# A change to a kernel

A Trainium2 kernel in raw Bass. Each change is traced through the code before it is run; then its result is given, and at the end why.

## The inputs

From the reference program:

~~~python
kernel_name = 'mk_seq_postln_d1_jaxref_r4_fa05a4'
~~~

The reference program's inputs, by name, type and shape:

~~~text
L0_attn_x: float32 [8, 1024, 256]
L0_attn_Wq: float32 [256, 256]
L0_attn_bq: float32 [256]
L0_attn_Wk: float32 [256, 256]
L0_attn_bk: float32 [256]
L0_attn_Wv: float32 [256, 256]
L0_attn_bv: float32 [256]
L0_attn_Wo: float32 [256, 256]
L0_attn_bo: float32 [256]
L0_ffn_router_w0: float32 [256, 32]
L0_ffn_wg0: float32 [32, 256, 128]
L0_ffn_wu0: float32 [32, 256, 128]
L0_ffn_wd0: float32 [32, 128, 256]
L0_ffn_router_w1: float32 [256, 32]
L0_ffn_wg1: float32 [32, 256, 128]
L0_ffn_wu1: float32 [32, 256, 128]
L0_ffn_wd1: float32 [32, 128, 256]
~~~

## The kernel

This version passes the check below. Parts that the changes do not touch are left out, as marked.

~~~python
import numpy as np
import math
import concourse.bass as bass
from concourse import mybir
from contextlib import ExitStack
F32, BF16, I32, U32 = mybir.dt.float32, mybir.dt.bfloat16, mybir.dt.int32, mybir.dt.uint32
F32R = mybir.dt.float32r
ALU, ACT, AX = mybir.AluOpType, mybir.ActivationFunctionType, mybir.AxisListType
P = 128
L, D, H, DH = 1024, 256, 16, 16
DC = D // P
G = 4
HALF = 512
# ... lines 14 to 16 left out
SPB = UPB * STEPS
# ... lines 18 to 20 left out
ROWS = NTERM * DH
# ... lines 22 to 27 left out
NSTK = 3
NBR, NAR, NPR = 3, 2, 3
# ... lines 30 to 33 left out
NE, HID, NG, TOPK = 32, 128, 2, 2
# ... lines 35 to 41 left out
def const_layout(nb):
    at, out = 0, {}
    for name, width in (("ident", P), ("iota", max(n_tiles(nb * L), nb * NE)), ("scan", KC), ("pid", 1), ("spots", TOPK)):
# ... lines 45 to 47 left out
SBUF_FROM, SBUF_TO = 16512, 229344
# ... lines 49 to 55 left out
def schedule(nb):
    b_jobs, a_jobs = {}, {}
    put = lambda jobs, t, *job: jobs.setdefault(t, []).append(job)
    for b in range(nb):
        start, end = SPB * b, SPB * (b + 1)
        for u in range(UPB):
            put(b_jobs, start + STEPS * u - 4, "M", UPB * b + u)
        for c, at in enumerate((start - 56, start - 24)):
# ... lines 64 to 70 left out
        at = chain_at(nb, b)
# ... lines 72 to 79 left out
def chain_at(nb, b):
    end = SPB * (b + 1)
    if b < nb - 2:
        at = dict(O=22, norm=30, scale=43, T=48, L=50, x1=48, top2=55, exp=67, route=68, choose=69, marks=72, R=76, ranks=77,
                  rank_sums=78, choices=84)
        rate = 1
    else:
        at = dict(O=22, norm=30, scale=40, T=42, L=43, x1=42, top2=45, exp=47, route=48, choose=48, marks=49, R=50, ranks=51,
                  rank_sums=52, choices=54, table=55, E=57)
        rate = 2
    return dict({name: end + t for name, t in at.items()}, rate=rate)
def list_at(nb, b, t):
    if b < nb - 3:
        return SPB * (b + 2) + 27 + LISTS * t, 1
    if b == nb - 3:
        return SPB * (b + 2) + 23 + LISTS * t // 2, 2
    return SPB * (b + 1) + 56 + t, 2
BLANK = 4
ROW = D + 1
NSET = 5
SPILL = 3 * P
LISTS = NG * TOPK
QUARTERS = 4
QUARTER = L // QUARTERS
HEADS, LONE_HEADS = (0, 2, 1, 3), (0, 1, 2, 3)
MAX_STEPS, NORM_STEPS, TOP_STEPS, ROUTE_STEPS, RANK_STEPS = 2, 2 * KC + 13, 2 * KC * NG + 2, 8, 11
SPLIT_STEPS = 8
SPILL_STEPS = 5
LAST_RANK_STEPS = 13
NXG, NXT, NY, NBK = 8, 3, 6, 4
# ... lines 110 to 117 stand in the diff
    return P + home(nb)
def list_rows(nb):
    return NE * region(nb) + 2 * SPILL
def scatter_rows(pool, source, g, kk, index, dram):
    return pool.indirect_dma_start(dram["rows"][g], bass.IndirectOffsetOnAxis(ap=index, axis=0), source, None)
def program(nc, nb, dram, cols, width):
    b_jobs, a_jobs = schedule(nb)
    n_steps = SPB * nb
    first = min(b_jobs)
    steps_end = n_steps + PV_LAG
    n_units = UPB * nb
    n_blank = NG * NE // BLANK
    heads_of = lambda t: HEADS if t + LEAD < n_steps else LONE_HEADS
    tokens = nb * L
    TT = nb * KC
    NT = n_tiles(tokens)
    N = NG * NT
    EARLY = n_early(tokens)
    b_no, a_no, nb_all, na_all = {}, {}, 0, 0
    for t in range(first, steps_end):
        if 0 <= t < n_steps:
            for j in heads_of(t):
# ... lines 140 to 150 left out
    with ExitStack() as ctx:
        ps = lambda name, shape: ctx.enter_context(nc.psum_tensor(name, shape, F32))
        sem = lambda name: ctx.enter_context(nc.semaphore(name))
        class Region:
            def __init__(self, at, end):
                self.at, self.end = at, end
            def tensor(self, name, shape, dt=F32):
                t = nc.alloc_sbuf_tensor_at(name + "_sb", shape, dt, offset=self.at)
                self.at += -(-math.prod(shape[1:]) * (2 if dt == BF16 else 4) // 32) * 32
                assert self.at <= self.end, (name, self.at, self.end)
                return t
        kept = Region(SBUF_FROM, SBUF_TO)
        sb = kept.tensor
        keep = {
            "rank": sb("rank", [P, TOPK, NG, 2 * KC]),
            "expert": sb("expert", [P, TOPK, NG, 2 * KC]),
# ... lines 167 to 174 left out
        WGU, WD, WE = NE * DC * 2 * HID, D, NE // WCHUNK
# ... lines 176 to 179 left out
        sb = w0.tensor
        x_t = sb("x_t", [P, DC, L])
        w_q, w_k, w_v = (sb(n, [P, DC, D]) for n in ("w_q", "w_k", "w_v"))
# ... lines 183 to 189 left out
        w_o = sb("w_o", [P, DC, D])
# ... lines 191 to 196 left out
        sb = w1.tensor
# ... lines 198 to 201 left out
        y = sb("y", [P, KC, D])
# ... lines 203 to 221 left out
        attn = Region(t_at, SBUF_TO)
        sb = attn.tensor
# ... lines 224 to 228 left out
        bo_row = sb("bo_row", [P, D])
# ... lines 230 to 236 left out
        x1_of = lambda b: x1_cols(parts[0][:, :, :].rearrange("p n l -> p (n l)") if b < nb - 2 else v_sb[b % 2][:, 0:KC * D])
        first_k_swapped = y[:, 0:L // D, :].rearrange("p t d -> p (t d)")
        swapped_of = lambda b, c, which: first_k_swapped if (b, c, which) == (0, 0, 1) else swapped_tile[:, :]
        ps_a = [ps(f"ps_a{i}", [P, 2, HALF]) for i in range(NAR)]
        ps_b = [ps(f"ps_b{i}", [P, HALF]) for i in range(NBR)]
        ps_o = ps("ps_o", [P, HALF])
# ... lines 243 to 264 left out
        scale_at = lambda b: last_use(b) + ADD_LAG + 5
        out_at = lambda b: scale_at(b) + KC // 2 + 1
        con = lambda name: consts[:, cols[name][0]:cols[name][0] + cols[name][1]]
# ... lines 268 to 334 left out
        def choose(pool, b):
# ... lines 336 to 344 left out
            for kk in range(TOPK):
                pool.tensor_copy(keep["expert"][:, kk, :, half], by(top_idx[:, :, kk])).then_inc(s_route, 1)
# ... lines 347 to 399 left out
        def attention_sync(sp):
# ... lines 401 to 407 left out
            def swap(b, c, which):
# ... lines 409 to 411 left out
                elif (b, c) != (0, 0):
# ... lines 413 to 484 left out
            def stage_in(b, t):
# ... lines 486 to 489 left out
                sp.dma_start(stage[t % 2][:, :, 0:D], dram["x1"][m * P:(m + 1) * P, :].unsqueeze(1).to_broadcast([P, TOPK, D])
# ... lines 491 to 498 left out
            def first_down(c):
                if c < 4:
                    sp.wait_ge(s_bfill, b_no[("S", STEPS * (n_units - 1) - 1, heads_of(STEPS * (n_units - 1) - 1)[-1])] + 1)
                elif c < 6:
# ... lines 503 to 547 left out
        def attention_gpsimd(pool):
# ... lines 549 to 561 left out
            for _, name, args in pool_order:
                if name == "split" and args == (0, 0):
                    pool.wait_ge(s_pool, SPLIT_STEPS)
                elif name == "split":
# ... lines 566 to 569 left out
                elif name == "bias_y":
                    b, = args
                    pool.wait_ge(s_y, FIRST_Y + 16 * (b + 1))
                    pool.tensor_tensor(y[:, :, :], y[:, :, :], bo_row[:, :].unsqueeze(1).to_broadcast([P, KC, D]),
                                       ALU.add).then_inc(s_pool, 1)
                elif name == "norm_o":
                    norm_o(pool, *args)
                elif name == "choose":
                    choose(pool, *args)
                elif name == "rank_sums":
                    rank_sums(pool, *args)
                elif name == "list":
# ... lines 582 to 588 left out
                    pool.tensor_copy(rows[:, :, D:ROW].bitcast(I32), keep["place"][:, :, m:m + 1]).then_inc(s_marked, 1)
# ... lines 590 to 594 left out
        def attention_scalar(act):
# ... lines 596 to 600 left out
            def arrived():
                filled[0] += 1
                act.wait_ge(s_bfill, filled[0])
                return ps_b[(filled[0] - 1) % NBR]
# ... lines 605 to 610 left out
            def values(b, i):
# ... lines 612 to 614 left out
                act.activation(v_sb[b % 2][:, i * H * VW:(i + 1) * H * VW].rearrange("p (h d) -> p h d", d=VW)[:, :, 0:DH],
                               src[:, 0:D].rearrange("p (h d) -> p h d", d=DH), ACT.Copy).then_inc(s_bdrain, 1)
            def columns(b, i):
# ... lines 618 to 622 left out
                act.activation(x1_of(b)[:, 2 * i:2 * i + 2, :, :], src[:, :].rearrange("p (a b c) -> p a b c", a=2, b=DC),
                               ACT.Copy).then_inc(s_bdrain, 1)
            def maxima_rows(u):
# ... lines 626 to 628 left out
                act.activation(max_rows[:, :], src[0:G * KC * NPART, 0:P], ACT.Copy).then_inc(s_bdrain, 1)
            for t in range(first, steps_end):
# ... lines 631 to 640 left out
                if 0 <= n < n_steps and n % KC == KC - 1:
# ... lines 642 to 645 left out
                    act.activation(o_raw[:, done % 2, :], ps_o[:, :], ACT.Copy).then_inc(s_ocp, 1)
                for name, *args in b_jobs.get(t, []):
                    if name in ("Q", "K"):
                        features("QK".index(name), *args)
                    elif name == "V":
                        values(*args)
                    elif name == "T":
# ... lines 653 to 666 left out
        def attention_tensor(pe):
            b_next, a_next = [0], [0]
            def b_tile():
# ... lines 670 to 673 left out
                return ps_b[n % NBR]
            def a_tile():
# ... lines 676 to 679 left out
                return ps_a[n % NAR]
            def features(which, b, c, q):
# ... lines 682 to 684 left out
                for dc in range(DC):
                    ins = pe.matmul(out[:, 0:QUARTER], w[:, dc, c * P:(c + 1) * P], x_t[:, dc, q * QUARTER:(q + 1) * QUARTER],
                                    start=dc == 0, stop=dc == DC - 1)
                ins.then_inc(s_bfill, 1)
            def values(b, i):
# ... lines 690 to 693 left out
                for dc in range(DC):
                    ins = pe.matmul(out[:, 0:D], x_t[:, dc, i * P:(i + 1) * P], w_v[:, dc, :],
                                    start=dc == 0, stop=dc == DC - 1)
                ins.then_inc(s_bfill, 1)
            def columns(b, i):
                out = b_tile()
                pe.wait_ge(s_scaled, KC * (b + 1))
                for a in range(2):
                    for dc in range(DC):
                        at = (a * DC + dc) * P
                        ins = pe.transpose(out[:, at:at + P], y[:, 2 * i + a, dc * P:(dc + 1) * P], con("ident"))
                ins.then_inc(s_bfill, 1)
            def maxima_rows(u):
# ... lines 707 to 710 left out
                pe.transpose(out[0:G * KC * NPART, 0:P], max_parts[:, :, :, :].rearrange("p s i n -> p (s i n)"),
                             con("ident")).then_inc(s_bfill, 1)
            def project_out(b, i):
                out = a_tile()
                pe.wait_ge(s_pool, norm_o_done(b))
                for c in range(DC):
                    ins = pe.matmul(out[:, 0, 0:D], o_feat[b % 2][:, c, i * P:(i + 1) * P], w_o[:, c, :],
                                    start=c == 0, stop=c == DC - 1)
                ins.then_inc(s_afill, 1)
            def route(b, i):
                out = a_tile()
                pe.wait_ge(s_bdrain, b_no[("T", b, i)] + 1)
                for a in range(2):
                    for dc in range(DC):
                        ins = pe.matmul(out[:, 0, a * NG * NE:(a + 1) * NG * NE], x1_of(b)[:, 2 * i + a, dc, :], router[:, dc, :],
                                        start=dc == 0, stop=dc == DC - 1)
                ins.then_inc(s_afill, 1)
            def count(b):
                out = a_tile()
                pe.wait_ge(s_route, ROUTE_STEPS * (b + 1))
                for half, lhs in enumerate((ones_bf, tri_bf)):
                    for kk in range(TOPK):
                        ins = pe.matmul(out[:, half, :], lhs[:, :], hot[kk][:, :, :, :].rearrange("p g t e -> p (g t e)"),
                                        start=kk == 0, stop=kk == TOPK - 1)
                ins.then_inc(s_afill, 1)
            def early_owners():
                out = a_tile()
                pe.wait_ge(s_owner, 1)
                pe.transpose(out[0:2, 0, 0:P], early_owner[:, :], con("ident")).then_inc(s_afill, 1)
# ... lines 740 to 749 left out
            def score(ta, side, kh, out):
# ... lines 751 to 755 left out
                ins = pe.matmul(out[:, kh, :], q_stack[u % NSTK][lo:lo + ROWS, jj, qt * P:(qt + 1) * P].bitcast(F32R),
                                k_stack[u % NSTK][lo:lo + ROWS, jj, kh * HALF:(kh + 1) * HALF].bitcast(F32R),
                                start=True, stop=True)
                if kh == 1:
                    ins.then_inc(s_afill, 1)
            def pv(t):
# ... lines 762 to 770 left out
                for j in range(G):
                    at = (kc * H + g * G + j) * VW
                    ins = pe.matmul(ps_o[32 * j:32 * j + 32, :], v[:, at:at + 32], probs[t % NPR][:, j, :],
                                    start=kc == 0, stop=kc == KC - 1)
                ins.then_inc(s_pv, 1)
            for t in range(first, steps_end):
# ... lines 777 to 789 left out
                for name, *args in b_jobs.get(t, []):
                    if name in ("Q", "K"):
                        features("QK".index(name), *args)
                    elif name == "V":
                        values(*args)
                    elif name == "T":
# ... lines 796 to 798 left out
                for name, *args in a_jobs.get(t, []):
                    if name == "O":
                        project_out(*args)
                    elif name == "L":
                        route(*args)
                    elif name == "R":
# ... lines 805 to 807 left out
        def attention_vector(vec):
            filled = [0]
            def arrived():
                filled[0] += 1
                vec.wait_ge(s_afill, filled[0])
                return ps_a[(filled[0] - 1) % NAR]
            def add_heads(b, i):
                src = arrived()
                vec.wait_ge(s_pool, pool_no[("bias_y", (b,))] + 1)
                vec.tensor_tensor(y[:, i, :], src[:, 0, 0:D], y[:, i, :], ALU.add).then_inc(s_adrain, 1)
# ... lines 818 to 887 left out
            def marks(b):
                half = slice(b % 2 * KC, (b % 2 + 1) * KC)
                vec.wait_ge(s_route, ROUTE_STEPS * b + 6)
                for kk in range(TOPK):
                    vec.tensor_tensor(hot[kk][:, :, :, :],
                                      con("iota")[:, 0:NE].unsqueeze(1).unsqueeze(1).to_broadcast([P, NG, KC, NE]),
                                      keep["expert"][:, kk, :, half].unsqueeze(3).to_broadcast([P, NG, KC, NE]),
# ... lines 895 to 906 left out
            def ranks_of_choices(b):
# ... lines 908 to 920 left out
                vec.scalar_tensor_tensor(listed[:, :, :, half], keep["expert"][:, :, :, half], float(region(nb)),
# ... lines 922 to 924 left out
            for b in range(nb):
# ... lines 926 to 928 left out
                end = SPB * (b + 1)
                if b < nb - 1:
                    at = chain_at(nb, b)
                    chores += [(end + 5, 1, recip(b)), (at["norm"], 2, norm(b)), (at["top2"], 3, top2(b)), (at["route"], 4, route(b)),
# ... lines 933 to 948 left out
            for kk in range(TOPK):
                vec.tensor_scalar(keep["place"][:, kk, :], con("iota")[:, 0:nb * KC], float(TOPK * P), con("spots")[:, kk:kk + 1],
                                  ALU.mult, ALU.add).then_inc(s_set, 1)
            vec.tensor_copy(tri_bf[:, :], tri).then_inc(s_set, 1)
            vec.tensor_copy(scan_bf[:, :].rearrange("p (n t) -> p n t", t=KC),
                            con("scan").unsqueeze(1).to_broadcast([P, NG * NE, KC])).then_inc(s_set, 1)
# ... lines 955 to 960 left out
            for t in range(first, steps_end):
                ta = t + LEAD
                if 0 <= ta < n_steps:
                    u, i = divmod(ta, STEPS)
                    if i == 0 and u >= 2:
                        vec.wait_ge(s_max, MAX_STEPS * (u - 1))
                    for k in range(2):
                        src = arrived()
                        vec.tensor_reduce(maxima[u % 2][:, 1 - k, i:i + 1], src[:, :, :].rearrange("p a q -> p (a q)"), AX.X,
                                          ALU.max).then_inc(s_adrain, 1)
                between(t)
                for name, *args in a_jobs.get(t, []):
                    if name == "O":
                        add_heads(*args)
                    elif name == "L":
                        take_logits(*args)
                    elif name == "R":
                        take_counts(*args)
                    else:
                        take_early()
            assert not [x for x in chores if next(x[2], None) is not None]
        tiles = Region(tiles_at, SBUF_TO)
# ... lines 983 to 990 stand in the diff
        more = Region(o_feat_at, o_feat_at + 16 * L)
        back += [more.tensor(f"back{i}", [P, TOPK, ROW]) for i in range(NBK, 2 * NBK)]
        spare = sb("spare", [P, 2, NG, P])
        owner_row = [sb(f"owner_row{g}", [4, P], I32) for g in range(NG)]
# ... lines 995 to 1000 stand in the diff
        down_at = lambda g: (WE if g == 0 else 0) * WD
        acc = w_gu[0][:, :].rearrange("p (t d) -> p t d", d=D)
        pair_of = lambda x: x.rearrange("p (k d) -> p k d", k=TOPK)
        ring = [b[:, :, 0:D] for b in back[0:NBK]] + [pair_of(w_d[:, (NE * WD + i * TOPK * D):(NE * WD + (i + 1) * TOPK * D)]) for i in range(2)]
        at_end = [pair_of(w_gu[1][:, i * TOPK * D:(i + 1) * TOPK * D]) for i in range(KC)]
        cut_room = Region(w1_at, w1_at + 16 * L)
        ones = cut_room.tensor("ones", [P, P])
        cuts_in = [cut_room.tensor(f"cuts_in{h}", [P, P]) for h in range(2)]
        spare_at = cut_room.tensor("spare_at", [P, 2])
        def table_room(room, S, halves):
            return dict(whole=room("whole", [P, S], I32), bounds=room("bounds", [P, NE + S]), ones=room("table_ones", [P, S]),
                        width=room("width", [P, S]), ends=room("ends", [P, S]), off=room("off", [P, S]),
                        below=room("below", [P, halves, S]), picked=room("picked", [P, halves, S]),
                        **{name: room("table_" + name, [P, halves, NE]) for name in ("mine", "part")},
                        **{name: room("table_" + name, [P, halves]) for name in ("ids", "seg", "base", "first", "held", "moved")})
        early_room = Region(totals_at, totals_at + 16 * HALF)
        early_owner = early_room.tensor("early_owner", [P, 2])
        early_table_room = table_room(lambda name, *x: early_room.tensor("early_" + name, *x), NE, 1)
        table_of_all = table_room(cut_room.tensor, nb * NE, 2)
        owner_of = [cut_room.tensor(f"owner{g}", [P, 2, 2]) for g in range(NG)]
        again_of = [cut_room.tensor(f"again{g}", [P, 2]) for g in range(NG)]
        table_steps = [0]
        def owner_table(vec, g, early):
# ... lines 1024 to 1032 left out
            expert = early_owner[:, 0:1] if early else owner_of[g][:, 0, :]
            row = early_owner[:, 1:2] if early else owner_of[g][:, 1, :]
            def step(ins):
                ins.then_inc(s_table, 1)
# ... lines 1037 to 1060 left out
            for h in range(halves):
                step(vec.tensor_scalar(ids[:, h:h + 1], con("pid"), float(h * P), None, ALU.add))
# ... lines 1063 to 1069 left out
            step(vec.tensor_tensor(below, each(con("iota")[:, 0:S], S), of_tile(seg, S), ALU.is_equal))
# ... lines 1071 to 1081 left out
            step(vec.tensor_tensor(part, mine, each(con("iota")[:, 0:NE], NE), ALU.mult))
            yield
            step(vec.tensor_reduce(expert, part, AX.X, ALU.add))
            yield
            step(vec.tensor_tensor(first, ids, base, ALU.subtract))
            yield
            step(vec.tensor_scalar(first, first, float(P), float(2 * P), ALU.mult, ALU.add))
            yield
            if not early:
                step(vec.tensor_tensor(part, mine, each(keep["counts"][:, nb, g, :], NE), ALU.mult))
                yield
                step(vec.tensor_reduce(held, part, AX.X, ALU.add))
                yield
                step(vec.tensor_tensor(part, mine, each(keep["spill"][:, g, :], NE), ALU.mult))
                yield
                step(vec.tensor_reduce(moved, part, AX.X, ALU.add))
                yield
                step(vec.tensor_tensor(held, first, held, ALU.min))
                yield
                step(vec.scalar_tensor_tensor(moved, held, float(region(nb)), moved, ALU.is_gt, ALU.mult))
                yield
                step(vec.tensor_tensor(again_of[g][:, :], first, held, ALU.subtract))
                yield
                step(vec.tensor_tensor(first, held, moved, ALU.add))
                yield
            step(vec.scalar_tensor_tensor(row, expert, float(region(nb)), first, ALU.mult, ALU.add))
            yield
# ... lines 1109 to 1116 stand in the diff
                          + [((name, g), OWNER_AT[g] + i) for g in range(NG) for i, name in ((0, "W"), (2, "C"))]):
            assert slot not in c_jobs and slot >= max(c_jobs, default=0)
            c_no[job] = len(c_no)
            c_jobs[slot] = job
        assert OWNER_AT[0] + 2 < EARLY - NXG
        uses = []
        for t in range(TT):
            b, i = divmod(t, KC)
            uses.append((NT + FIRST_AT + 2 * t, 0, t))
            uses.append((NT + n_covered(b) + LAST_AT + (2 if b < nb - 2 else 1) * i, 1, t))
        uses.sort()
        use_no = {(which, t): n for n, (_, which, t) in enumerate(uses)}
        assert all(use_no[0, t] < use_no[1, t] for t in range(TT))
        in_ring = [n for n, (_, which, t) in enumerate(uses) if not (which and t >= TT - KC)]
        place_of = {n: i for i, n in enumerate(in_ring)}
        s_use = [sem(f"ring_in{i}") for i in range(len(ring))]
        s_end = [sem(f"end_in{i}") for i in range(KC)]
        use_full = {}
        full = [0] * len(ring)
        for n in in_ring:
            full[place_of[n] % len(ring)] += 16 * (1 if uses[n][1] else 2)
            use_full[n] = full[place_of[n] % len(ring)]
# ... lines 1139 to 1143 left out
        s_gu, s_silu, s_hid = sem("gate_up_done"), sem("gate_made"), sem("hidden_made")
        s_ht, s_htc, s_down, s_yr = sem("hidden_transposed"), sem("hidden_t_made"), sem("down_done"), sem("y_rows_made")
        s_placed = [sem(f"y_placed{i}") for i in range(NY)]
        s_again, s_remarked = [sem(f"stage_again{i}") for i in range(2 * NBK)], sem("stage_remarked")
        s_listed = [sem(f"stage_listed{i}") for i in range(2 * NBK)]
        s_cfill, s_cdrain = sem("chain_filled"), sem("chain_drained")
# ... lines 1150 to 1152 left out
        HT_FROM = NT + FIRST_AT
# ... lines 1154 to 1162 left out
        def load_gate_up(sp, g, c):
            w = WE * DC * 2 * HID
            sp.dma_start(w_gu[g][:, c * w:(c + 1) * w],
                         dram[f"w_gu{g}"][:, c * WE:(c + 1) * WE].rearrange("p e c s h -> p (e c s h)")).then_inc(s_w1[c] if g else s_w0, 16)
        def load_down(sp, g, c):
            at = down_at(g) + c * WE * WD
            sp.dma_start(w_d[:, at:at + WE * WD],
                         dram[f"w_d{g}"][:, c * WE:(c + 1) * WE].rearrange("p e d -> p (e d)")).then_inc(s_d1[c] if g else s_d0, 16)
        def placed(eng, n):
            eng.wait_ge(s_placed[n % NY], 16 * (n // NY + 1))
        def stored(eng, n):
            for i in range(NY):
# ... lines 1175 to 1185 left out
        def owners_known(eng, n):
            if n == 0:
                eng.wait_ge(s_adrain, na_all)
            elif n == EARLY:
                eng.wait_ge(s_cdrain, c_no["W", 0] + 1)
            elif n == NT:
                eng.wait_ge(s_cdrain, c_no["W", 1] + 1)
        def load_rows(sp, n):
# ... lines 1194 to 1199 left out
            elif n == 2:
                attention_over(sp)
            elif n == EARLY:
                all_listed(sp, 2 * KC)
            elif n == NT:
# ... lines 1205 to 1210 left out
            sp.dma_start(x_rows[n % NXG][:, :], dram["rows"][g][bass.ds(at, P), :]).then_inc(s_x[n % NXG], 16)
        def finish_sync(sp):
            def load_stage(m):
# ... lines 1214 to 1217 left out
                sp.dma_start(back[i][:, :, 0:D], dram["x1"][n * P:(n + 1) * P, :].unsqueeze(1).to_broadcast([P, TOPK, D])
# ... lines 1219 to 1244 left out
            def weights():
                for i, c in enumerate((0, 1, 4, 5, 6, 7, 2, 3)):
                    yield W1_AT + 6 * i
                    if i == 0:
                        sp.wait_ge(s_cdrain, len(c_no))
# ... lines 1250 to 1257 left out
            def combined():
                for n, (slot, which, t) in enumerate(uses):
# ... lines 1260 to 1277 left out
                    else:
                        if t % KC == 0:
                            sp.wait_ge(s_gu, N)
# ... lines 1281 to 1288 left out
            for n in range(2, SLOTS + AHEAD):
                if n < N:
# ... lines 1291 to 1294 left out
        def finish_gpsimd(pool):
            def place_y(n):
                pool.wait_ge(s_yr, n + 1)
                pool.indirect_dma_start(dram["y"][n // NT],
                                        bass.IndirectOffsetOnAxis(ap=spot[n % NSP][:, :], axis=0),
                                        y_rows[n % NY][:, :], None).then_inc(s_placed[n % NY], 16)
            def mark(m):
# ... lines 1302 to 1304 left out
                pool.tensor_copy(back[i][:, :, D:ROW].bitcast(I32), keep["place"][:, :, n:n + 1]).then_inc(s_remarked, 1)
# ... lines 1306 to 1322 left out
                    yield LIST_AT[0] + m - KC
                    if m == KC:
                        pool.wait_ge(s_rank, RANK_STEPS * (nb - 1) + LAST_RANK_STEPS)
                    scatter(m, 0)
                    scatter(m, 1)
                for m in range(2 * KC, 3 * KC):
                    yield LIST_AT[1] + 4 * (m - 2 * KC)
                    scatter(m, 0)
                    yield LIST_AT[1] + 4 * (m - 2 * KC) + 2
                    scatter(m, 1)
            run = paced(listing())
            for n in range(N):
                place_y(n)
                run(n)
        def finish_scalar(act):
            b = nb - 1
            def columns(n):
                act.wait_ge(s_tx, n + 1)
                if n == 0:
                    attention_over(act)
                if n - NXT + 1 > 0:
                    act.wait_ge(s_gu, n - NXT + 1)
# ... lines 1345 to 1358 stand in the diff
                    act.wait_ge(s_cfill, c_no[("T", i)] + 1)
                    act.activation(x1_of(b)[:, 2 * i:2 * i + 2, :, :], ps_id[:, :].rearrange("p (a b c) -> p a b c", a=2, b=DC),
                                   ACT.Copy).then_inc(s_cdrain, 1)
            def chain():
                yield DEN_AT + 1
                spread_inverse(act, b, range(1, H, 2))
                for i in range(2):
                    yield SCALE_AT + i
                    act.wait_ge(s_norm, NORM_STEPS * nb)
                    for a in range(4 * i, 4 * i + 4):
                        act.activation(y[:, a, :], y[:, a, :], ACT.Identity, bias=shift[:, a:a + 1],
                                       scale=rstd[:, a:a + 1]).then_inc(s_scaled, 1)
                yield TOP_AT + 1
                act.wait_ge(s_top, TOP_STEPS * b + KC * NG + 2)
                act.activation(exps[:, :], shifted[:, :], ACT.Exp).then_inc(s_eexp, 1)
            def finish():
                for b in range(nb):
                    for i in range(KC):
                        yield scale_at(b) + i // 2
                        if i == 0:
                            act.wait_ge(s_scales, b + 1)
                        t = b * KC + i
                        act.activation(acc[:, t, :], acc[:, t, :], ACT.Identity, bias=shift2[:, b % 2, i:i + 1],
                                       scale=rstd2[:, b % 2, i:i + 1]).then_inc(s_fin, 1)
            def hidden_columns(m):
                act.wait_ge(s_ht, m + 1)
                if m - 1 > 0:
                    act.wait_ge(s_down, m - 1)
                act.activation(hidden_t[m % 2][:, :], ps_h[:, 0:P], ACT.Copy).then_inc(s_htc, 1)
            drained, going = paced(drains()), [paced(x()) for x in (chain, finish)]
            o_out(act, n_units - 1)
            for m in range(2):
                columns(m)
            for n in range(SLOTS):
# ... lines 1393 to 1402 stand in the diff
                    run(n)
        def finish_tensor(pe):
            b = nb - 1
            def transpose_x(n):
                if n == 0:
                    attention_over(pe)
                pe.wait_ge(s_x[n % NXG], 16 * (n // NXG + 1))
                if n - 1 > 0:
                    pe.wait_ge(s_xc, n - 1)
                for dc in range(DC):
                    ins = pe.transpose(ps_x[n % 2][:, dc, :], x_rows[n % NXG][:, dc * P:(dc + 1) * P], con("ident"))
                ins.then_inc(s_tx, 1)
            def gate_up(n, e):
                g, i = divmod(n, NT)
                if n == 0:
                    pe.wait_ge(s_w0, 16 * WCHUNK)
# ... lines 1419 to 1428 stand in the diff
            def transpose_h(n):
# ... lines 1430 to 1436 stand in the diff
                    pe.wait_ge(s_d0, 16 * WCHUNK)
# ... lines 1438 to 1446 stand in the diff
                for c in range(DC):
                    ins = pe.matmul(ps_id[:, 0:D], o_feat[b % 2][:, c, i * P:(i + 1) * P], w_o[:, c, :],
                                    start=c == 0, stop=c == DC - 1)
                ins.then_inc(s_cfill, 1)
            def transpose_x1(i):
                pe.wait_ge(s_scaled, KC * b + 2 * (i + 1))
                for a in range(2):
                    for dc in range(DC):
                        at = (a * DC + dc) * P
                        ins = pe.transpose(ps_id[:, at:at + P], y[:, 2 * i + a, dc * P:(dc + 1) * P], con("ident"))
                ins.then_inc(s_cfill, 1)
            def route(i):
                for a in range(2):
                    for dc in range(DC):
                        ins = pe.matmul(ps_id[:, a * NG * NE:(a + 1) * NG * NE], x1_of(b)[:, 2 * i + a, dc, :], router[:, dc, :],
                                        start=dc == 0, stop=dc == DC - 1)
                ins.then_inc(s_cfill, 1)
            def count(i):
                pe.wait_ge(s_route, ROUTE_STEPS * nb)
                for kk in range(TOPK):
                    ins = pe.matmul(ps_id[:, :], (ones_bf, tri_bf)[i][:, :], hot[kk][:, :, :, :].rearrange("p g t e -> p (g t e)"),
                                    start=kk == 0, stop=kk == TOPK - 1)
                ins.then_inc(s_cfill, 1)
            def owners(g):
                pe.wait_ge(s_cuts, 3 * g + 1)
                pe.transpose(ps_id[0:4, 0:P], owner_of[g][:, :, :].rearrange("p w h -> p (w h)"), con("ident")).then_inc(s_cfill, 1)
            def cuts(g):
                pe.wait_ge(s_cuts, 3 * g + 3)
                for h in range(2):
                    ins = pe.matmul(ps_id[:, h * P:(h + 1) * P], ones[:, :], cuts_in[h][:, :], start=True, stop=True)
                ins.then_inc(s_cfill, 1)
            def chain(n):
                name, i = c_jobs[n]
                if c_no[name, i]:
                    pe.wait_ge(s_cdrain, c_no[name, i])
                if name == "O":
                    project_out(i)
                elif name == "T":
                    transpose_x1(i)
                elif name == "L":
                    route(i)
                elif name == "R":
                    count(i)
                elif name == "W":
                    owners(i)
                else:
                    cuts(i)
# ... lines 1494 to 1509 stand in the diff
                    chain(n)
        def finish_vector(vec):
            b = nb - 1
            half = slice(b % 2 * KC, (b % 2 + 1) * KC)
            tile = slice(b * KC, (b + 1) * KC)
            n_log = KC * NG
            def drained(name, i):
                vec.wait_ge(s_cfill, c_no[name, i] + 1)
            def drains():
                for i in range(KC):
                    yield O_AT + i + 1
                    drained("O", i)
                    if i == 0:
                        vec.wait_ge(s_pool, pool_no[("bias_y", (b,))] + 1)
                    vec.tensor_tensor(y[:, i, :], ps_id[:, 0:D], y[:, i, :], ALU.add).then_inc(s_cdrain, 1)
                for i in range(KC // 2):
                    yield L_AT + i + 1
                    drained("L", i)
                    vec.tensor_copy(logits[:, 2 * NG * i:2 * NG * (i + 1), :],
                                    ps_id[:, 0:2 * NG * NE].rearrange("p (a e) -> p a e", e=NE)).then_inc(s_cdrain, 1)
                yield R_AT + 1
                drained("R", 0)
                vec.tensor_copy(totals[:, :].rearrange("p (g e t) -> p g t e", g=NG, t=KC),
                                ps_id[:, :].rearrange("p (g t e) -> p g t e", g=NG, t=KC)).then_inc(s_cdrain, 1)
                yield R_AT + 2
                drained("R", 1)
                vec.tensor_copy(rank_of[:, :], ps_id[:, :]).then_inc(s_cdrain, 1)
                for g in range(NG):
                    yield OWNER_AT[g] + 1
                    drained("W", g)
                    vec.tensor_copy(owner_row[g][:, :], ps_id[0:4, 0:P]).then_inc(s_cdrain, 1)
                    yield OWNER_AT[g] + 3
# ... lines 1542 to 1544 left out
                    vec.scalar_tensor_tensor(to.bitcast(I32), ps_id[:, 0:2 * P].rearrange("p (h n) -> p h n", h=2), con("pid"), to,
                                             ALU.is_gt, ALU.mult).then_inc(s_cdrain, 1)
            def chain():
# ... lines 1548 to 1561 left out
                for i in range(KC):
                    yield O_AT + i + 1
                    vec.wait_ge(s_cdrain, c_no["O", i] + 1)
# ... lines 1565 to 1577 left out
                for i in range(KC // 2):
                    yield L_AT + i + 1
                    vec.wait_ge(s_cdrain, c_no["L", i] + 1)
# ... lines 1581 to 1601 left out
                for kk in range(TOPK):
                    yield TOP_AT + 6 + kk
                    vec.tensor_tensor(hot[kk][:, :, :, :],
                                      con("iota")[:, 0:NE].unsqueeze(1).unsqueeze(1).to_broadcast([P, NG, KC, NE]),
                                      keep["expert"][:, kk, :, half].unsqueeze(3).to_broadcast([P, NG, KC, NE]),
# ... lines 1607 to 1613 left out
                vec.wait_ge(s_cdrain, c_no["R", 0] + 1)
# ... lines 1615 to 1625 left out
                vec.wait_ge(s_cdrain, c_no["R", 1] + 1)
                vec.wait_ge(s_rank, at + 4)
                vec.tensor_tensor(rr, rr, get(totals[:, :]).rearrange("p g e t -> p g t e"), ALU.add).then_inc(s_rank, 1)
                number = con("iota")[:, 1:NE + 1].unsqueeze(1).to_broadcast([P, NG, NE])
# ... lines 1630 to 1662 left out
                vec.scalar_tensor_tensor(listed[:, :, :, half], keep["expert"][:, :, :, half], float(region(nb)),
                                         keep["rank"][:, :, :, half], ALU.mult, ALU.add).then_inc(s_rank, 1)
                yield R_AT + 8
                vec.memset(ones[:, :], 1.0).then_inc(s_table, 1)
                table_steps[0] += 1
                for g in range(NG):
                    slot = OWNER_AT[g] - 5
                    for i, _ in enumerate(owner_table(vec, g, False)):
                        if i % 6 == 0:
                            yield slot + i // 6
                    yield OWNER_AT[g] + 1
                    if g:
                        vec.wait_ge(s_cfill, c_no["C", 0] + 1)
                    for h in range(2):
                        vec.tensor_scalar(cuts_in[h][:, :], con("ident"), again_of[g][:, h:h + 1], None, ALU.mult).then_inc(s_cuts, 1)
                        vec.tensor_scalar(spare_at[:, h:h + 1], con("pid"), float(tokens * TOPK + h * P * P), None, ALU.add).then_inc(s_table, 1)
                    table_steps[0] += 2
                    vec.wait_ge(s_table, table_steps[0])
                    for h in range(2):
                        vec.tensor_scalar(spare[:, h, g, :], con("iota")[:, 0:P], float(P), spare_at[:, h:h + 1],
                                          ALU.mult, ALU.add).then_inc(s_table, 1)
                    table_steps[0] += 2
# ... lines 1685 to 1692 stand in the diff
                    place = x_rows[n % NXG][:, D:ROW].bitcast(I32)
                    if n < EARLY:
                        vec.tensor_copy(spot[n % NSP][:, :], place).then_inc(s_spot, 1)
                    else:
                        if n in (EARLY, NT):
# ... lines 1698 to 1707 stand in the diff
                    vec.tensor_copy(hidden_t[m % 2][:, :], ps_h[:, 0:P]).then_inc(s_htc, 1)
            def combined():
                for n, (slot, which, t) in enumerate(uses):
                    yield slot + ADD_LAG
                    if n in place_of:
                        r = place_of[n] % len(ring)
                        rows = ring[r]
                        vec.wait_ge(s_use[r], use_full[n])
                    else:
                        rows = at_end[t % KC]
                        vec.wait_ge(s_end[t % KC], 16)
                    if which:
                        vec.wait_ge(s_add, TOPK * (use_no[0, t] + 1))
                    for kk in range(TOPK):
                        if kk:
                            vec.wait_ge(s_add, TOPK * n + kk)
                        vec.scalar_tensor_tensor(acc[:, t, :], rows[:, kk, :], keep["weight"][:, kk, which, t:t + 1], acc[:, t, :],
                                                 ALU.mult, ALU.add).then_inc(s_add, 1)
                    if which:
                        vec.wait_ge(s_add, TOPK * (n + 1))
                        vec.bn_stats(stats2[:, t // KC % 2, t % KC, :], acc[:, t, :]).then_inc(s_stat, 1)
            def scales():
                for b in range(nb):
                    two = b % 2
                    at = (KC + 12) * b
                    stats, mean_var, rstd, shift = stats2[:, two], mean_var2[:, two], rstd2[:, two], shift2[:, two]
                    slot = scale_at(b) - 4
                    yield slot
                    if b > 1:
                        vec.wait_ge(s_fin, KC * (b - 1))
                    vec.wait_ge(s_stat, KC * (b + 1))
                    for i in range(KC):
                        vec.bn_aggr(mean_var[:, i, :], stats[:, i, :]).then_inc(s_norm2, 1)
                    yield slot + 1
                    vec.wait_ge(s_norm2, 2 * DC + at + KC)
                    for i, _ in enumerate(inverse_root(vec, s_norm2, 2 * DC + at + KC, mean_var[:, :, 1], rstd, half_var2[:, two], newton2[:, two])):
                        if i == 5:
                            yield slot + 2
                    vec.wait_ge(s_norm2, 2 * DC + at + KC + 12)
                    vec.scalar_tensor_tensor(shift[:, :], mean_var[:, :, 0], -1.0, rstd[:, :], ALU.mult, ALU.mult).then_inc(s_scales, 1)
# ... lines 1748 to 1754 stand in the diff
        block = ctx.enter_context(nc.Block())
        @block.sync
        def _(sp):
            attention_sync(sp)
            finish_sync(sp)
        @block.gpsimd
        def _(pool):
            attention_gpsimd(pool)
            finish_gpsimd(pool)
        @block.scalar
        def _(act):
            attention_scalar(act)
            finish_scalar(act)
        @block.tensor
        def _(pe):
            attention_tensor(pe)
            finish_tensor(pe)
        @block.vector
        def _(vec):
            attention_vector(vec)
            finish_vector(vec)
def inverse_root(vec, s_done, at, var, rstd, half_var, scratch):
# ... lines 1777 to 1794 left out
def tables(nb):
# ... lines 1796 to 1804 left out
    put("ident", np.eye(P, dtype=np.float32))
# ... lines 1806 to 1810 left out
def host_arrays(inp, nb):
    x = np.ascontiguousarray(inp["attn_x"][:nb])
    by_dim = np.arange(D).reshape(DC, P // DH, DH).transpose(0, 2, 1).reshape(D)
    chunks = lambda w: np.ascontiguousarray(w.reshape(DC, P, -1).transpose(1, 0, 2))
    out = {
        "x_t": np.ascontiguousarray(x.transpose(0, 2, 1).reshape(nb, DC, P, L).transpose(0, 2, 1, 3)),
        "x": np.ascontiguousarray(x.reshape(nb, KC, P, D).transpose(0, 2, 1, 3)),
# ... lines 1818 to 1823 left out
        "bo_row": np.ascontiguousarray(np.broadcast_to(inp["attn_bo"][None, :], (P, D))),
# ... lines 1825 to 1828 left out
    by_chunk = lambda w: w.reshape(NE, DC, P, HID).transpose(2, 0, 1, 3)
    for g in range(NG):
        out[f"w_gu{g}"] = np.ascontiguousarray(np.stack([by_chunk(inp[f"ffn_wg{g}"]), by_chunk(inp[f"ffn_wu{g}"])], axis=3))
        out[f"w_d{g}"] = np.ascontiguousarray(inp[f"ffn_wd{g}"].transpose(1, 0, 2))
    return out
def build(nc, nb, a):
# ... lines 1835 to 1840 left out
    dram["x1"] = nc.dram_tensor("x1_dram", [tokens, D], F32, kind="Internal").ap()
    dram["rows"] = [nc.dram_tensor(f"rows_dram{g}", [list_rows(nb), ROW], F32, kind="Internal").ap() for g in range(NG)]
    dram["y"] = [nc.dram_tensor(f"y_dram{g}", [tokens * TOPK + n_tiles(tokens) * P, D], F32, kind="Internal").ap() for g in range(NG)]
    program(nc, nb, dram, cols, width)
def kernel(**inputs):
# ... lines 1846 to 1852 left out
    args["out"] = nc.dram_tensor("out", (nb, L, D), F32, kind="ExternalOutput").ap()
    build(nc, nb, args)
    return run_bass_kernel_spmd(nc, [arrays], core_ids=[0]).results[0]["out"]
~~~

## The check

Each version is built for the chip and then run in the instruction-level simulator with its race detector on. The run must end, and the outputs must be finite and agree with the reference within bounds. A version can fail by a data race, a semaphore race, a deadlock, NaN or inf, wrong values, a read of memory that it has not written, or a refusal by the build. The simulator fills memory that was never written with NaN and refuses most reads of bytes that still belong to an earlier tile. The race detector takes semaphore waits and drains, with what follows from them, as order. Queue order serves between TensorE's matmuls and transposes, except in the row-tile case below; on another engine it does not order a compute instruction's write after an earlier compute instruction's read, whatever the distance. It also counts as data races, when nothing orders them, two engines on one PSUM bank and 32-partition quadrant, reads included; two matmuls from different row tiles of one tiling mode into one bank and quadrant; and two Pool instructions in which different Q7 cores both read or both write the same 16 partitions, the cores being counted from each operand's start partition. A wait on an engine's compute instruction covers its earlier compute instructions. Most reads of SBUF or PSUM bytes last written under another tensor's name are refused, padding included.

## Change 1, to the kernel above

~~~diff
--- before.py
+++ after.py
@@ -110,8 +110,10 @@
 NSP = 2 * NY
 DEN_AT, NORM_AT, O_AT, SCALE_AT, T_AT, L_AT, TOP_AT, R_AT = 2, 8, 13, 24, 25, 29, 34, 42
 OWNER_AT, LIST_AT, MARK_AT, STAGE_AT, W1_AT = (56, 66), (46, 84), 39, 31, 84
-FIRST_AT, LAST_AT, ADD_LAG = 8, 6, 4
+FIRST_AT, LAST_AT, ADD_LAG = 9, 7, 4
 AHEAD = 8
+NGU, HT_LAG, DOWN_LAG = 3, 2, 3
+TWO_Y = OWNER_AT[1] + 4
 def home(nb):
     return nb * L - 2 * P
 def region(nb):
@@ -983,8 +985,8 @@
         sb = tiles.tensor
         x_rows += [sb(f"x_rows{i}", [P, ROW]) for i in range(2, NXG)]
         x_cols = [sb(f"x_cols{i}", [P, DC, P]) for i in range(NXT)]
-        gate = [sb(f"gate{i}", [P, HID]) for i in range(2)]
-        hidden = [sb(f"hidden{i}", [P, HID]) for i in range(2)]
+        gate = [sb(f"gate{i}", [P, HID]) for i in range(NGU)]
+        hidden = [sb(f"hidden{i}", [P, HID]) for i in range(NGU)]
         hidden_t = [sb(f"hidden_t{i}", [P, P]) for i in range(2)]
         y_rows = [sb(f"y_rows{i}", [P, D]) for i in range(NY)]
         back = [sb(f"back{i}", [P, TOPK, ROW]) for i in range(NBK)]
@@ -995,6 +997,7 @@
         spot = [sb(f"spot{i}", [P, 1], I32) for i in range(NSP)]
         stats2, mean_var2 = sb("stats2", [P, 2, KC, 6]), sb("mean_var2", [P, 2, KC, 2])
         rstd2, half_var2, newton2, shift2 = (sb(n, [P, 2, KC]) for n in ("rstd2", "half_var2", "newton2", "shift2"))
+        print('tiles end', tiles.at, SBUF_TO)
         weights0, weights1 = Region(w0_at, w1_at), Region(w1_at, t_at)
         w_gu = [weights0.tensor("w_gu0", [P, WGU]), weights1.tensor("w_gu1", [P, WGU])]
         w_d = weights0.tensor("w_d", [P, (NE + WE) * WD])
@@ -1109,8 +1112,9 @@
             vec.tensor_scalar(row, row, float(-P), None, ALU.add).then_inc(s_owner if early else s_cuts, 1)
             yield
         ps_x = [ps_a[0][:, i, :].rearrange("p (c q) -> p c q", q=P) for i in range(2)]
-        ps_g = [ps_a[1][:, i, :] for i in range(2)]
-        ps_h, ps_y, ps_id = ps_b[0], ps_b[1:3], ps_o
+        ps_g = [ps_a[1][:, 0, :], ps_a[1][:, 1, :], ps_b[2]]
+        ps_h, ps_y, ps_id = ps_b[0], [ps_b[1], ps_o], ps_o
+        y_bank = lambda m: ps_y[m % 2 if m >= TWO_Y else 0]
         c_no, c_jobs = {}, {}
         for job, slot in ([(("O", i), O_AT + i) for i in range(KC)] + [(("T", i), T_AT + i) for i in range(KC // 2)]
                           + [(("L", i), L_AT + i) for i in range(KC // 2)] + [(("R", i), R_AT + i) for i in range(2)]
@@ -1345,14 +1349,14 @@
                 act.activation(x_cols[n % NXT][:, :, :], ps_x[n % 2][:, 0:DC, :], ACT.Copy).then_inc(s_xc, 1)
             def silu(n):
                 act.wait_ge(s_gu, n + 1)
-                if n - 1 > 0:
-                    act.wait_ge(s_hid, n - 1)
-                act.activation(gate[n % 2][:, :], ps_g[n % 2][:, 0:HID], ACT.Silu).then_inc(s_silu, 1)
+                if n >= NGU:
+                    act.wait_ge(s_hid, n - NGU + 1)
+                act.activation(gate[n % NGU][:, :], ps_g[n % NGU][:, 0:HID], ACT.Silu).then_inc(s_silu, 1)
             def rows_out(m):
                 act.wait_ge(s_down, m + 1)
                 if m >= NY:
                     placed(act, m - NY)
-                act.activation(y_rows[m % NY][:, :], ps_y[m % 2][:, 0:D], ACT.Copy).then_inc(s_yr, 1)
+                act.activation(y_rows[m % NY][:, :], y_bank(m)[:, 0:D], ACT.Copy).then_inc(s_yr, 1)
             def drains():
                 for i in range(KC // 2):
                     yield T_AT + i + 1
@@ -1393,10 +1397,10 @@
                 drained(n)
                 if n < N:
                     silu(n)
-                if HT_FROM < n <= N:
-                    hidden_columns(n - 1)
-                if 2 <= n < N + 2:
-                    rows_out(n - 2)
+                if HT_FROM <= n - HT_LAG < N:
+                    hidden_columns(n - HT_LAG)
+                if 0 <= n - DOWN_LAG < N:
+                    rows_out(n - DOWN_LAG)
                 if n + 2 < N:
                     columns(n + 2)
                 for run in going:
@@ -1419,10 +1423,10 @@
                 elif g == 1 and i < NE and i % WE == 0:
                     pe.wait_ge(s_w1[i // WE], 16)
                 pe.wait_ge(s_xc, n + 1)
-                if n - 1 > 0:
-                    pe.wait_ge(s_hid, n - 1)
+                if n >= NGU:
+                    pe.wait_ge(s_hid, n - NGU + 1)
                 for dc in range(DC):
-                    ins = pe.matmul(ps_g[n % 2][:, 0:2 * HID], x_cols[n % NXT][:, dc, :],
+                    ins = pe.matmul(ps_g[n % NGU][:, 0:2 * HID], x_cols[n % NXT][:, dc, :],
                                     w_gu[g][:, bass.ds(e * (DC * 2 * HID) + dc * 2 * HID, 2 * HID)],
                                     start=dc == 0, stop=dc == DC - 1)
                 ins.then_inc(s_gu, 1)
@@ -1430,7 +1434,7 @@
                 pe.wait_ge(s_hid, n + 1)
                 if n > 0:
                     pe.wait_ge(s_htc, n)
-                pe.transpose(ps_h[:, 0:P], hidden[n % 2][:, :], con("ident")).then_inc(s_ht, 1)
+                pe.transpose(ps_h[:, 0:P], hidden[n % NGU][:, :], con("ident")).then_inc(s_ht, 1)
             def down(n, e):
                 g, i = divmod(n, NT)
                 if n == 0:
@@ -1438,9 +1442,11 @@
                 elif g == 1 and i < NE and i % WE == 0:
                     pe.wait_ge(s_d1[i // WE], 16)
                 pe.wait_ge(s_htc, n + 1)
-                if n - 1 > 0:
-                    pe.wait_ge(s_yr, n - 1)
-                pe.matmul(ps_y[n % 2][:, 0:D], hidden_t[n % 2][:, :], w_d[:, bass.ds(e * D + down_at(g), D)],
+                if n == TWO_Y + 1:
+                    pe.wait_ge(s_cdrain, len(c_no))
+                elif n > 0:
+                    pe.wait_ge(s_yr, n if n <= TWO_Y else n - 1)
+                pe.matmul(y_bank(n)[:, 0:D], hidden_t[n % 2][:, :], w_d[:, bass.ds(e * D + down_at(g), D)],
                           start=True, stop=True).then_inc(s_down, 1)
             def project_out(i):
                 pe.wait_ge(s_norm2, 2 * DC)
@@ -1494,16 +1500,16 @@
             expert = {}
             transpose_x(0)
             transpose_x(1)
-            for n in range(N + 2):
+            for n in range(N + DOWN_LAG):
                 if n < N:
                     owners_known(pe, n)
                     row, at, _, col = owner_at(n)
                     expert[n] = pe.value_load(row[at:at + 1, col:col + 1], min_val=0, max_val=NE - 1)
                     gate_up(n, expert[n])
-                if 1 <= n <= N:
-                    transpose_h(n - 1)
-                if 2 <= n:
-                    down(n - 2, expert.pop(n - 2))
+                if 0 <= n - HT_LAG < N:
+                    transpose_h(n - HT_LAG)
+                if 0 <= n - DOWN_LAG:
+                    down(n - DOWN_LAG, expert.pop(n - DOWN_LAG))
                 if n + 2 < N:
                     transpose_x(n + 2)
                 if n in c_jobs:
@@ -1685,8 +1691,8 @@
             def tile_work(n):
                 if n < N:
                     vec.wait_ge(s_silu, n + 1)
-                    if n - 1 > 0:
-                        vec.wait_ge(s_ht, n - 1)
+                    if n >= NGU:
+                        vec.wait_ge(s_ht, n - NGU + 1)
                     g, i = divmod(n, NT)
                     if n >= NSP:
                         placed(vec, n - NSP)
@@ -1698,10 +1704,10 @@
                             vec.wait_ge(s_cdrain, c_no["C", g] + 1)
                         vec.tensor_tensor(spot[n % NSP][:, :], place, spare[:, i // P, g, i % P:i % P + 1].bitcast(I32),
                                           ALU.max).then_inc(s_spot, 1)
-                    vec.tensor_tensor(hidden[n % 2][:, :], gate[n % 2][:, :], ps_g[n % 2][:, HID:2 * HID],
+                    vec.tensor_tensor(hidden[n % NGU][:, :], gate[n % NGU][:, :], ps_g[n % NGU][:, HID:2 * HID],
                                       ALU.mult).then_inc(s_hid, 1)
-                if 1 <= n <= HT_FROM:
-                    m = n - 1
+                if 0 <= n - HT_LAG < HT_FROM:
+                    m = n - HT_LAG
                     vec.wait_ge(s_ht, m + 1)
                     if m - 1 > 0:
                         vec.wait_ge(s_down, m - 1)
@@ -1748,7 +1754,7 @@
             taken, going = paced(drains()), [paced(x()) for x in (chain, combined, scales)]
             for n in range(SLOTS):
                 taken(n)
-                if n < N + 2:
+                if n < N + HT_LAG:
                     tile_work(n)
                 for run in going:
                     run(n)
~~~

### Trace

1. Hunks in order.
- Constants: FIRST_AT 8→9, LAST_AT 6→7; new NGU=3, HT_LAG=2, DOWN_LAG=3, TWO_Y=OWNER_AT[1]+4=70.
- SBUF: `gate` and `hidden` go from 2 to 3 buffers each. A host `print` is added.
- PSUM: `ps_g` gains `ps_b[2]`; `ps_y` becomes `[ps_b[1], ps_o]`; `y_bank(m)` selects between them. `ps_id` stays `ps_o`.
- Scalar: `silu` uses % NGU and a new s_hid wait; `rows_out` uses `y_bank`; `hidden_columns` runs at lag 2, `rows_out` at lag 3.
- Tensor: `gate_up` and `transpose_h` use % NGU; `down` gets new s_yr/s_cdrain waits; the loop runs N+3 trips.
- Vector: s_ht wait, `hidden` % NGU, `hidden_t` copy at lag 2, bound N+HT_LAG.

2. Does the triple `ps_g` keep each bank until both readers finish? `gate_up(n)` waits `s_hid, n - NGU + 1`. For n=3 this is s_hid>=1, so hidden(0) is done, and Vector had waited `s_silu, n + 1` before it, so Scalar's read of bank 0 is done too. For n=100, s_hid>=98 covers tile 97, the previous user of bank 100%3=1. For n=0,1,2 no wait is needed among tiles. Scalar reads columns 0:128 and Vector 128:256 of one bank, which could collide, but the s_silu wait separates them. The outputs are 256 fp32 columns, inside one 2 KiB bank.

3. First use of `ps_b[2]` moves from down(1) in trip 3 to gate_up(2) in trip 2. Might an attention reader of that bank remain? gate_up(2) waits s_xc>=3. `columns(2)` is issued in Scalar's slot 0, after everything in `attention_scalar`; a wait on an engine's compute instruction covers its earlier compute instructions. The printed `ps_b` drains (`values`, `columns`, `maxima_rows`) are Scalar activations. `attention_over(pe)` also comes first, though its body is left out. Closed for the printed readers by `pe.wait_ge(s_xc, n + 1)`.

4. `gate` reuse: silu(n) overwrites gate[n%3] after s_hid>=n-2, so tile n-3 was read. `hidden` reuse: Vector at n waits s_ht>=n-2, so transpose_h(n-3) is finished. n=3: s_ht>=1, which Tensor issues in trip 2. At n=N-1 the same distance holds. No cycle: the producer sits in Tensor trip n-1, before gate_up(n).

5. `ps_h` and `hidden_t`. transpose_h(m) waits s_hid>=m+1 and s_htc>=m, so the single bank was copied out. The copy m waits s_ht>=m+1 and s_down>=m-1, so down(m-2), the last reader of hidden_t[m%2], is complete. Handover at HT_FROM=NT+9: Vector handles `0 <= n - HT_LAG < HT_FROM`, Scalar `HT_FROM <= n - HT_LAG < N`. Every m is taken once. Around the handover, transpose_h(HT_FROM) waits for Vector's last s_htc, so the count cannot be met out of order. Scalar's wait line for hidden columns keeps s_down>=m-1.

6. `ps_y` before TWO_Y. Everything goes to `ps_b[1]`. down(1) waits s_yr>=1, down(69) s_yr>=69, down(70) s_yr>=70: each previous rows_out has read. The bank is never overwritten early.

7. `ps_o` from tile 71. y_bank(70)=ps_y[0], y_bank(71)=ps_y[1]=ps_o. Can a chain job still hold ps_o? The jobs total 8+4+4+2+2+2=22 and each printed drain increments s_cdrain once. The last, ("C",1), is issued in trip 68 and drained in Vector's slot 69. down(71) is in trip 74 and waits `s_cdrain, len(c_no)`. Since that is the complete total, increments from Scalar and Vector cannot substitute for each other. All reads of `ps_id` precede the write. No chain matmul follows slot 68.

8. Does replacing the s_yr wait at n=71 lose anything? down(71) writes a bank with no earlier y. down(72) writes ps_b[1], last used by 70, and waits s_yr>=71, which means rows 0..70 are out. down(73) on ps_o waits s_yr>=72, covering row 71. Steady state to N-1 is n-1 for two banks. Closed.

9. Deadlock on Tensor/Scalar: in trip n, gate_up(n) needs columns(n) (Scalar slot n-2) and hidden n-3. transpose_h(n-2) needs hidden n-2 and copy n-3 (slot n-1). down(n-3) needs copy n-3 (slot n-1) and, while tiles are below 71, rows_out(n-4), again slot n-1. Scalar slot n-1 needs gate_up(n-1), transpose_h(n-3), down(n-4), transpose_x(n+1): all trip n-1 or before. Slot n therefore depends only on slots n-1 and same-trip instructions already placed ahead. In Vector slot n, `hidden` needs silu(n); the copy of n-2 needs transpose_h(n-2) of trip n, whose s_hid>=n-1 was met in slot n-2. No loop.

10. Chain: `taken(n)` on Vector precedes tile_work(n). A drain in slot k+1 needs chain(k), at the end of trip k. Trip k's tile work needs only Vector slots through k-1 and Scalar through k-1, as step 9 gives; `chain(k)` may also need the drain of slot k, which `taken(k)` or `drained(k)` makes first. No cycle there.

11. Pool: place_y(n) waits s_yr>=n+1, now one slot later. At n=46 listing waits for s_rank steps which Vector makes up to about slot 49. Scalar's rows_out(m) needs placement m-6, so it can run to m=52, slot 55; Vector can reach slot 50. The larger lag gives this more room. Spot: Vector rewrites spot[n%12] after placed(n-12), whose rows left Scalar in slot n-9. Pool's spot read is covered because s_yr(n) follows down(n), transpose_h(n) and s_hid(n), and spot(n) is issued before that hidden.

12. Combination and weights. FIRST_AT and LAST_AT move one slot with rows_out. Group 0's final rows_out is slot NT+2; the first load stands at NT+9, first add at NT+13. `ring[4:6]` overlays group 0's last down weights; loads of stored y follow down(NT-1). The waits before the later `load_down` calls and in the sync loop are left out. Shifting trip NT+1 to NT+2 for down(NT-1) takes one of the 8 slots of row prefetch, and the printed part shows no block. The value of SLOTS is left out; Scalar needs N+3 slots for the last rows_out, and the last use stands at NT+n_covered+7 onward with ADD_LAG 4 and output behind it, so a shortage is not shown.

13. Registers: `expert` holds four live values (n..n-3) instead of three. Each is popped in down. Four is a small number for one engine; the Trainium skill does not say a limit.

14. Space: `tiles` grows by 2×512=1024 bytes per partition. With KC=8 the printed list after the change is 6336+3072+1536+1536+1024+6144+8320+2048+1024+384+384+128+256=32192 bytes. `tiles_at` is left out, so the distance to 229344 cannot be formed. The `assert self.at <= self.end` would refuse an overflow; this stays as the open risk, and the `print` of the end shows that this is a tight region. `more` and `cut_room` have fixed starts and do not move.

15. Weighing: every printed access is ordered and no wait cycle appears. The riskiest new access is down(71) writing `ps_o`, shared with the chain; `pe.wait_ge(s_cdrain, len(c_no))` closes it. The remaining doubt is the unseen room for 1024 bytes (H) and unseen waits tied to the lag (B or D). The forecast is that the version passes.

Verdict before the run: it passes the check (chance of passing: 77 in 100).

### Result

The version passed the check.

## Why change 1 passed

A near version failed with a data race:

~~~text
PsumBankConflict: PSUM bank conflict (core 0): PE WRITE(ps_b1) and the earlier Activation READ(ps_b1) both use PSUM bank 5, partitions 0-31, and nothing orders them: the earlier instruction is Activation instruction #2454 and engine PE is only synchronized with Activation instructions through #2453.
Prior Instruction I-17191 : ACT Activation wait:S[down_done]>=1 out=[dt.float32@y_rows0_sb_133_set:[[256, 128], [1, 256]]] in=[dt.float32@ps_b1_set:[[512, 128], [1, 256]], 0, 1, 0] func=ActivationFunctionType.Copy  update:S[y_rows_made]++1
[cut]
~~~

From that version to this one:

~~~diff
--- before.py
+++ after.py
@@ -109,9 +109,10 @@
 NXG, NXT, NY, NBK = 8, 3, 6, 4
 NSP = 2 * NY
-NGU, HT_LAG, DOWN_LAG = 3, 2, 3
 DEN_AT, NORM_AT, O_AT, SCALE_AT, T_AT, L_AT, TOP_AT, R_AT = 2, 8, 13, 24, 25, 29, 34, 42
 OWNER_AT, LIST_AT, MARK_AT, STAGE_AT, W1_AT = (56, 66), (46, 84), 39, 31, 84
 FIRST_AT, LAST_AT, ADD_LAG = 9, 7, 4
 AHEAD = 8
+NGU, HT_LAG, DOWN_LAG = 3, 2, 3
+TWO_Y = OWNER_AT[1] + 4
 def home(nb):
     return nb * L - 2 * P
@@ -1113,5 +1114,6 @@
         ps_x = [ps_a[0][:, i, :].rearrange("p (c q) -> p c q", q=P) for i in range(2)]
         ps_g = [ps_a[1][:, 0, :], ps_a[1][:, 1, :], ps_b[2]]
-        ps_h, ps_y, ps_id = ps_b[0], [ps_b[1][:, i * D:(i + 1) * D] for i in range(2)], ps_o
+        ps_h, ps_y, ps_id = ps_b[0], [ps_b[1], ps_o], ps_o
+        y_bank = lambda m: ps_y[m % 2 if m >= TWO_Y else 0]
         c_no, c_jobs = {}, {}
         for job, slot in ([(("O", i), O_AT + i) for i in range(KC)] + [(("T", i), T_AT + i) for i in range(KC // 2)]
@@ -1355,5 +1357,5 @@
                 if m >= NY:
                     placed(act, m - NY)
-                act.activation(y_rows[m % NY][:, :], ps_y[m % 2], ACT.Copy).then_inc(s_yr, 1)
+                act.activation(y_rows[m % NY][:, :], y_bank(m)[:, 0:D], ACT.Copy).then_inc(s_yr, 1)
             def drains():
                 for i in range(KC // 2):
@@ -1441,7 +1443,9 @@
                     pe.wait_ge(s_d1[i // WE], 16)
                 pe.wait_ge(s_htc, n + 1)
-                if n - 1 > 0:
-                    pe.wait_ge(s_yr, n - 1)
-                pe.matmul(ps_y[n % 2], hidden_t[n % 2][:, :], w_d[:, bass.ds(e * D + down_at(g), D)],
+                if n == TWO_Y + 1:
+                    pe.wait_ge(s_cdrain, len(c_no))
+                elif n > 0:
+                    pe.wait_ge(s_yr, n if n <= TWO_Y else n - 1)
+                pe.matmul(y_bank(n)[:, 0:D], hidden_t[n % 2][:, :], w_d[:, bass.ds(e * D + down_at(g), D)],
                           start=True, stop=True).then_inc(s_down, 1)
             def project_out(i):
~~~

The riskiest place is the bank written by `down`. Until tile 70 `y_bank` returns `ps_y[0]`, which is `ps_b[1]`, so each matmul reuses the bank of the row copy just before it. `pe.wait_ge(s_yr, n if n <= TWO_Y else n - 1)` makes down(1) wait for 1 and down(70) for 70.

The near version put two halves of `ps_b[1]` in `ps_y` and made `down` wait on `s_yr` for `n - 1` only, with no `s_yr` wait at all for n=1. The message's read waits `down_done>=1` and writes `y_rows0`, so it is rows_out(0). The PE write is likely down(1). Its `s_htc` wait reaches Vector's copy of tile 1, which follows Vector's wait for silu(3), and silu(3) stands just before rows_out(0) on Scalar. That fits order reaching #2453 but not #2454.

The deciding rule, in the message and the Trainium skill's PSUM page: two engines on one bank and quadrant need an order, even at disjoint columns. The skill page says the chip does not arbitrate such a collision; the near version on a chip is not run.

From tile 71 the two entries are two banks. down(71) waits `s_cdrain, len(c_no)`, all 22 drains, before taking `ps_o`; from down(72) on, `n - 1` covers the tile two earlier.

The trace in hindsight. The forecast was right. Step 6 decided it: one bank until tile 70, with the wait for the immediately preceding row copy. Steps 7 and 8 closed the move to `ps_o`: 22 jobs, the last issued in trip 68 and drained in slot 69, down(71) in trip 74. Step 14's sum of 32192 bytes recounts. Steps 3 (`attention_over`), 11 ("about slot 49"), 12 (row prefetch, `SLOTS`), 13 (register limit) and 14 (`tiles_at`) rested on left-out lines or a guess. The pass settles that the 1024 bytes fit, that four live expert values build, and that the unseen waits tied to the lag neither race nor hang in the simulator.

To carry over. When a matmul output is double-buffered in PSUM, check that the buffers are in different banks or quadrants; two column halves of one bank and quadrant need the wait of a single buffer. When it borrows another job's bank, check that its first write waits for that job's last read.
